# A change to a kernel

A Trainium2 kernel in raw Bass. Each change is traced through the code before it is run; then its result is given, and at the end why.

## The inputs

From the reference program:

~~~python
kernel_name = 'mk_gnn_resnorm_d2_gnn_r32_673f43'
_drawn_inputs = setup_inputs
def setup_inputs(seed: int=0):
    np.random.seed(seed)
    _w = jnp.asarray
    def _rec_inputs():
        import jax
        import jax.numpy as jnp
        _gk = jax.random.key(seed)
        x = 0.5001 + 0.2887 * jax.random.normal(jax.random.fold_in(_gk, 1), (3125, 128), jnp.float32)
        _s = jax.random.randint(jax.random.fold_in(_gk, 2), (50000,), 0, 3125, jnp.int32)
        _d = jax.random.randint(jax.random.fold_in(_gk, 3), (50000,), 0, 3125, jnp.int32)
        _loop = jnp.arange(3125, dtype=jnp.int32)
        src = jnp.concatenate([_s, _d, _loop])
        dst = jnp.concatenate([_d, _s, _loop])
        _o = jnp.argsort(dst, stable=True)
        src = src[_o]
        dst = dst[_o]
        edge_type_9 = jax.random.randint(jax.random.fold_in(_gk, 12), (103125,), 0, 9, jnp.int32)
        return (x, src, dst, edge_type_9)
    x, src, dst, edge_type_9 = _rec_inputs()
    def _L0_gnn_setup():
        import jax, jax.numpy as jnp
        import numpy as np
        N_NODES = 50000
        HIDDEN = 128
        N_REL = 9
        N_LAYERS = 3
        N_EDGES = 18750
        key = jax.random.key(seed)
        k1, k2, k3, k4, k5 = jax.random.split(key, 5)
        edge_index = jax.random.randint(k1, (2, N_EDGES), 0, N_NODES, dtype=jnp.int64 if jax.config.jax_enable_x64 else jnp.int32)
        edge_type = jax.random.randint(k2, (N_EDGES,), 0, N_REL, dtype=edge_index.dtype)
        embeddings = jax.random.uniform(k3, (N_NODES, HIDDEN), dtype=jnp.float32)
        weights = jax.random.uniform(k4, (N_LAYERS, N_REL, HIDDEN, HIDDEN), dtype=jnp.float32)
        biases = jax.random.uniform(k5, (N_LAYERS, N_REL, HIDDEN), dtype=jnp.float32)
        return {'edge_index': edge_index, 'edge_type': edge_type, 'embeddings': embeddings, 'weights': weights, 'biases': biases}
    _L0_gnn_all = _L0_gnn_setup()
    _L0_gnn_in = {k: v for k, v in _L0_gnn_all.items() if k in ('weights', 'biases')}
    del _L0_gnn_all
    def _L1_gnn_setup():
        import jax, jax.numpy as jnp
        import numpy as np
        N_NODES = 1250
        N_EDGES = 20000
        D_FEAT = 128
        key = jax.random.key(seed)
        k1, k2, k3, k4 = jax.random.split(key, 4)
        x = jax.random.normal(k1, (N_NODES, D_FEAT), dtype=jnp.float32)
        beta = jax.random.uniform(k2, (1,), dtype=jnp.float32)
        row = jax.random.randint(k3, (N_EDGES,), 0, N_NODES)
        col = (row + 1 + jax.random.randint(k4, (N_EDGES,), 0, N_NODES - 1)) % N_NODES
        edge_index = jnp.stack([row, col]).astype(jnp.int64)
        return {'x': x, 'beta': beta, 'edge_index': edge_index}
    _L1_gnn_all = _L1_gnn_setup()
    _L1_gnn_in = {k: v for k, v in _L1_gnn_all.items() if k in ('beta',)}
    del _L1_gnn_all
    return {'x': x, 'src': src, 'dst': dst, 'edge_type_9': edge_type_9, 'L0_gnn_weights': _L0_gnn_in['weights'], 'L0_gnn_biases': _L0_gnn_in['biases'], 'L1_gnn_beta': _L1_gnn_in['beta']}
def setup_inputs(seed=0):
    import zlib
    import numpy as np
    out = dict(_drawn_inputs(seed))
    spreads = {}
    factors = {}
    for name, (base, spread) in spreads.items():
        noise = np.random.default_rng([zlib.crc32(name.encode()), seed]).standard_normal(out[name].shape)
        drawn = base * np.exp(spread * noise) if base else spread * noise
        out[name] = jnp.asarray(drawn.astype(out[name].dtype))
    for name, factor in factors.items():
        out[name] = (out[name] * factor).astype(out[name].dtype)
    return out
~~~

## The kernel

This version passes the check below. Parts that the changes do not touch are left out, as marked.

~~~python
from contextlib import ExitStack
import concourse.bass as bass
from concourse import mybir
F32 = mybir.dt.float32
BF16 = mybir.dt.bfloat16
F16 = mybir.dt.float16
I32 = mybir.dt.int32
I16 = mybir.dt.int16
ALU = mybir.AluOpType
ACT = mybir.ActivationFunctionType
AX = mybir.AxisListType
P = 128
U = 8
HALF = 4
RB = 102
GR = 62
BODY = 24
PAIRS = 8
SLOTS = 4
# ... lines 20 to 24 left out
ROW_BIT = 15
DIGIT = 11
ROW = 12
WHOLE = 1023
def gnn_program(nc, x, src, dst, edge_type, weights, biases, beta, out):
    N, D = x.shape
    E = src.shape[0]
    L, R = weights.shape[0], weights.shape[1]
    NB = -(-N // P)
    NP = NB * P
    LAST = N - (NB - 1) * P
    RF = R * D
    ET = -(-E // (P * U)) * U
# ... lines 38 to 40 left out
    MB = -(-N // RB)
    NK = MB + 1
    PAD_ROW = MB * RB
    NT = -(-((E + MB * (P - 1)) // P) // BODY) * BODY
# ... lines 45 to 47 left out
    LAP = MB - 1
    ROUNDS = GT // GR
    assert GT + LAP <= NT and ROUNDS * GR == GT and GR >= LAP + BODY and NT % PAIRS == 0 and PAIRS % SLOTS == 0
    SLOT_SHIFT = 16
    SLOT_MUL = -(-(1 << SLOT_SHIFT) // GR)
    assert GT * SLOT_MUL < 1 << 24 and all(t * SLOT_MUL >> SLOT_SHIFT == t // GR for t in range(GT))
    HN = -(-MB // SLOTS)
    TC = -(-NT // P)
    PW = P + 32
# ... lines 57 to 63 stand in the diff
    ROW_MUL = -(-(1 << ROW_SHIFT) // RB)
    BLOCK_SHIFT = 10
    NINTH_SHIFT = 13
    NINTH_MUL = -(-(1 << NINTH_SHIFT) // R)
    JB = 5
    JOINT_MUL = -(-(1 << BLOCK_SHIFT) // JB)
    assert PAD_ROW * ROW_MUL < 1 << 24 and all(n * ROW_MUL >> ROW_SHIFT == n // RB for n in range(PAD_ROW + 1))
# ... lines 71 to 75 left out
    G3 = 3 * D
    XC = RF // G3
    XU = 5
# ... lines 79 to 82 left out
    BANKS = -(-NP // 512)
# ... lines 84 to 103 left out
    CW = JB * RB
    assert CG <= 8 - XB and CW <= 512 and SLOTS * D <= 512
    CB = 10
    CR = 5
    CTURNS = -(-NT // CB)
# ... lines 109 to 122 left out
    VW = D + 1
# ... lines 124 to 127 left out
    RING = 38
# ... lines 129 to 132 left out
    counts = nc.dram_tensor("edge_counts", (NB, P, NP), F32, kind="Internal").ap()
    absent = nc.dram_tensor("edge_absent", (NB, P, NP), BF16, kind="Internal").ap()
    with ExitStack() as ctx:
        def sb(name, shape, dt=F32):
            return ctx.enter_context(nc.sbuf_tensor(name, shape, dt))
        def sem(name):
            return ctx.enter_context(nc.semaphore(name))
        nodes = sb("nodes", [P, NB, D + 1])
        wsb = sb("wsb", [P, L * R, D])
        bias = sb("bias", [P, L * RF])
        hB = sb("hB", [P, NP])
        ident = sb("ident", [P, P])
        negi = sb("negi", [P, P], BF16)
        diag = sb("diag", [P, 3 * P], BF16)
        zerob = sb("zerob", [P, 512], BF16)
        ones = sb("ones", [P, P])
        iota_w = sb("iota_w", [P, RB])
        steps_down = sb("steps_down", [P, CG * P], F16)
        x0st = sb("x0st", [P, X0 - 2, 3 * D])
        arrays = sb("arrays", [P, 9, KW])
        gix, b7, tab = (arrays[:, n, :].bitcast(I32) for n in (0, 2, 3))
# ... lines 154 to 159 stand in the diff
        oh = sb("oh", [P, U, P])
        sm = sb("sm", [P, 11, NK])
        smi = sb("smi", [P, 3, NK], I32)
        number = sb("number", [P, TC])
        tilecol = sb("tilecol", [P, TC])
        shiftcol = sb("shiftcol", [P, 1])
        stats = sb("stats", [P, NB, 6])
# ... lines 167 to 169 left out
        overrun = sb("overrun", [P, EARLY + 1])
        again_made = sb("again_made", [P, 2], I32)
        REGION = 26900
        region = sb("region", [P, REGION])
        used = [0]
        def part(words, dt=F32):
            a = region[:, used[0]:used[0] + words]
# ... lines 177 to 186 stand in the diff
        oh_s = part(KR * NT // 2, F16).rearrange("p (u s) -> p u s", u=KR)
        hot_q = part(KR * P // 2, F16).rearrange("p (u q) -> p u q", u=KR)
        pick = part(TC * PW).rearrange("p (c g) -> p c g", c=TC)
        wordt = part(TC * P)
# ... lines 191 to 202 stand in the diff
        hn = part(MB * D)
        grow = part(GR * D)
        xst = part(XU * RF).rearrange("p (u w) -> p u w", u=XU)
        gpair = xst.rearrange("p u w -> p (u w)")[:, 0:NT].bitcast(I32)
        cl = part(CR * CG * P // 2, F16).rearrange("p (u w) -> p u w", u=CR)
        cr = part(CR * CW // 2, F16).rearrange("p (u w) -> p u w", u=CR)
        stage = part(NB * RB)
        mkst = part(NB * RB // 2, BF16)
        assert used[0] <= banks_at_word
        used[0] = 0
# ... lines 213 to 221 left out
        ltri = oh[:, 0, :]
# ... lines 223 to 229 left out
        spare = oh[:, 2:8, :].rearrange("p u d -> p (u d)")
        x0 = [x0st[:, q, :] for q in range(X0 - 2)] + [spare[:, 0:G3], spare[:, G3:2 * G3]]
        iota_r = iota_w[:, 0:RB]
        ps = ctx.enter_context(nc.psum_tensor("ps", [P, 8, 512], F32))
        lane_r = ps[:, 5, 0:RB]
        lane_h = ps[:, 5, RB:RB + CG * P // 2].bitcast(F16)
        assert RB + CG * P // 2 <= 512
# ... lines 237 to 242 stand in the diff
        s_fill = sem("s_fill")
        s_scat = sem("s_scat")
        s_x0t = sem("s_x0t")
        s_x0c = sem("s_x0c")
        s_x0m = sem("s_x0m")
        s_x0e = sem("s_x0e")
        s_x0d = [sem(f"s_x0d{u}") for u in range(X0)]
# ... lines 250 to 285 left out
        s_sh = sem("s_sh")
        s_cl = [sem(f"s_cl{u}") for u in range(3)]
        s_bs = sem("s_bs")
        s_be = sem("s_be")
        s_bw = sem("s_bw")
        s_bv = sem("s_bv")
        s_oe = sem("s_oe")
# ... lines 293 to 298 stand in the diff
                a[0:1, bass.ds(k * n, n)], engines=[eng.engine], min_val=least, max_val=most)[1]
        def sums_at(k):
            return nc.values_load_multi_w_load_instructions(
                blkt[0:1, bass.ds(k * SLOTS, SLOTS)], engines=[mybir.EngineType.DVE], min_val=0, max_val=(MB - 1) * D,
                skip_runtime_bounds_check_because="blkt holds D times a group from 0 to MB - 1, made in this program")[1]
        def steps_at(k):
            both = nc.values_load_multi_w_load_instructions(
# ... lines 306 to 318 left out
        def _(dve):
            steps = [0]
            def step(ins, mark=None):
                steps[0] += 1
                ins.then_inc(s_d, 1)
                dve.wait_ge(s_d, steps[0])
                if mark:
                    marks[mark] = steps[0]
            dve.sem_inc(s_add, 2 * SLOTS)
# ... lines 328 to 334 stand in the diff
            nc_.memset(zerob[:, :], 0.0)
            nc_.memset(nodes[:, :, D:VW], 1.0)
            nc_.memset(big[:, :], BIG)
            step(nc_.memset(tab[:, 0:NT], 0), "filler")
            dve.wait_ge(s_edges, 3 * 48)
# ... lines 340 to 366 stand in the diff
            nc_.tensor_scalar(smi[:, 1, :], smi[:, 1, :], 7, None, ALU.arith_shift_right)
            nc_.tensor_scalar(smi[:, 2, :], smi[:, 0, :], 7, None, ALU.arith_shift_right)
            nc_.tensor_scalar(smi[:, 0, :], smi[:, 0, :], P - 1, None, ALU.bitwise_and)
# ... lines 370 to 408 stand in the diff
            step(nc_.tensor_tensor_reduce(out=sm[:, 9, 0:MB], in0=ident[:, 0:MB], in1=tot[:, 0:MB], scale=1.0,
                                          scalar=0.0, op0=ALU.mult, op1=ALU.add, accum_out=shiftcol[:, 0:1]))
            nc_.tensor_scalar(shiftw, ones[:, :], shiftcol[:, 0:1], None, ALU.mult)
            step(nc_.tensor_tensor_reduce(out=sm[:, 9, :], in0=ident[:, 0:NK], in1=te, scale=1.0, scalar=0.0,
                                          op0=ALU.mult, op1=ALU.add, accum_out=endcol[:, 0:1]))
            step(nc_.tensor_scalar(ends[:, :], te[:, 0:MB], 1.0, None, ALU.add))
            for k in range(EARLY):
                ins = nc_.tensor_scalar(overrun[:, k:k + 1], te[:, REACH[k] - 1:REACH[k]], float(AT_TURN[k] * BODY), None, ALU.is_gt)
            step(ins)
            step(nc_.tensor_reduce(overrun[:, EARLY:EARLY + 1], overrun[:, 0:EARLY], AX.X, ALU.max))
            nc_.tensor_copy(again_made[:, 0:1], overrun[:, EARLY:EARLY + 1])
            nc_.tensor_scalar(again_made[:, 1:2], overrun[:, EARLY:EARLY + 1], float(16 * EARLY), None, ALU.mult)
# ... lines 421 to 427 stand in the diff
            nc_.tensor_scalar(parts[1], posi[:, CP:ET], 7, None, ALU.arith_shift_right)
            nc_.tensor_scalar(parts[2], word[:, CP:ET], DIGIT, None, ALU.arith_shift_right)
            step(nc_.tensor_scalar(parts[3], word[:, CP:ET], (1 << DIGIT) - 1, None, ALU.bitwise_and))
            for n in range(4):
                ins = nc_.tensor_copy(cols[:, 0:4 * EP].rearrange("p (t w) -> p t w", w=4)[:, :, n], parts[n])
            step(ins, "columns")
# ... lines 434 to 436 left out
            def plan(k):
                if k == 0:
                    dve.wait_ge(s_t, 3)
                    for u in range(X0):
                        dve.wait_ge(s_x0d[u], 16 * (-(-(NB * XC - u) // X0)))
# ... lines 442 to 473 left out
            for t in range(EP):
# ... lines 475 to 478 left out
                nc_.tensor_scalar(hot_q[:, k, :], iota_s[:, 0:P], q, None, ALU.is_equal).then_inc(s_hot, 1)
                nc_.tensor_scalar(oh_s[:, k, :], iota_s, c, None, ALU.is_equal).then_inc(s_cell, 1)
# ... lines 481 to 483 left out
            dve.wait_ge(s_put, EP // KS)
            for n in range(2):
                nc_.tensor_copy(wide[:, n * HW:(n + 1) * HW], ps[:, n, 0:HW]).then_inc(s_d, 1)
            steps[0] += 2
            dve.wait_ge(s_d, steps[0])
# ... lines 489 to 499 left out
            def cell_hots(q):
                nc_.tensor_scalar(cl[:, q % CR, :], lane_h, key1[:, q:q + 1], None, ALU.is_equal)
                nc_.tensor_scalar(cr[:, q % CR, :], lane_h[:, 0:CW], key2[:, q:q + 1], None, ALU.is_equal).then_inc(s_co, 1)
# ... lines 503 to 543 left out
            def take_tiles(l, i, cells):
                first = NT * l
                for u in range(BODY):
                    n, t = divmod(u, SLOTS)
                    if t == 0:
                        bs = sums_at(i * (BODY // SLOTS) + n)
                        dve.wait_ge(s_used, (first + i * BODY + u) // SLOTS + 1)
                    one_hot(first + i * BODY + u + U)
                    for q, c in PARTS[u]:
                        if cells and c == 1:
                            dve.wait_ge(s_ct, i * CB + (CB * TURNS * l + q + 1))
                            cell_hots(i * CB + (CB * TURNS * l + q + CR - 1))
                    dve.wait_ge(s_add, i * BODY + (first + u + 2 * SLOTS))
                    h = hn[0:RB, bass.ds(bs[t], D)]
                    nc_.tensor_tensor(h, h, ps[0:RB, 6 + n % 2, t * D:(t + 1) * D], ALU.add).then_inc(s_add, 1)
            turned, made, stored = [0], [0], [0] * XU
            def take_turned(groups, banks, relu=True):
                for j, g in enumerate(range(groups[0], groups[-1] + 1, SLOTS)):
                    lo, hi = g * RB, min(g + SLOTS, groups[-1] + 1) * RB
                    dve.wait_ge(s_tn, turned[0] + 1)
                    summed = ps[:, banks[j % len(banks)], 0:hi - lo]
# ... lines 565 to 570 left out
            def take_made(l, blocks, banks, clear=False):
                for j, (b, c) in enumerate((b, c) for b in blocks for c in range(XC)):
# ... lines 573 to 577 left out
                    dve.wait_ge(s_xm, made[0] + 1)
                    nc_.tensor_tensor(xst[:, u, c * G3:(c + 1) * G3], ps[:, banks[j % len(banks)], 0:G3],
                                      bias[:, l * RF + c * G3:l * RF + (c + 1) * G3], ALU.add).then_inc(s_xe, 1)
# ... lines 581 to 608 left out
            for b in range(0, NB, 4):
                n = min(4, NB - b)
                dve.wait_ge(s_t, T0 + b // 4 + 1)
# ... lines 612 to 630 left out
            for c in range(BANKS):
                dve.wait_ge(s_ut, c + 1)
                nc_.tensor_scalar(hA[:, 512 * c:512 * c + WIDTH[c]], hB[:, 512 * c:512 * c + WIDTH[c]], betab[:, 0:1],
                                  None, ALU.mult).then_inc(s_bt, 1)
            def keep_max(a):
# ... lines 636 to 638 left out
                best = run[:, c % 2, 0:w]
                if j == 0:
                    nc_.tensor_copy(best, ring[:, a % RING, 0:w]).then_inc(s_mx, 1)
                else:
                    dve.wait_ge(s_mx, a)
                    nc_.tensor_tensor(best, best, ring[:, a % RING, 0:w], ALU.max).then_inc(s_mx, 1)
            def find_top(c):
# ... lines 646 to 651 left out
                nc_.tensor_tensor(spread[0:w, 0:n * wide_].rearrange("p (b m) -> p b m", b=n),
                                  ident[0:w, 0:wide_].unsqueeze(1).to_broadcast([w, n, wide_]),
                                  top[0:w, BL * c:BL * c + n].unsqueeze(2).to_broadcast([w, n, wide_]),
                                  ALU.mult).then_inc(s_dg, 1)
            def shifted(b):
# ... lines 657 to 660 left out
                nc_.tensor_tensor(s_, s_, shift[:, c % 2, 0:SW[c]], ALU.add).then_inc(s_bs, 1)
            def weighted(b):
# ... lines 663 to 668 left out
                nc_.scalar_tensor_tensor(out=e, in0=e, scalar=1.0, in1=ct[:, k % 3, j % JL, 0:SW[c]],
                                         op0=ALU.min, op1=ALU.mult).then_inc(s_bw, 1)
# ... lines 671 to 673 left out
            def finish(c, part_):
                w, b0, n = SR[c], BL * c, SB[c]
                if part_:
                    dve.wait_ge(s_d, outs[0])
# ... lines 678 to 680 left out
                elif part_ == 1:
# ... lines 682 to 686 left out
                    ins.then_inc(s_d, 1)
                    outs[0] = steps[0]
                    dve.sem_inc(s_oe, 1)
# ... lines 690 to 700 left out
                ins.then_inc(s_d, 1)
# ... lines 702 to 734 left out
            dve.wait_ge(s_d, outs[0])
# ... lines 736 to 740 left out
            dve.wait_ge(s_a, 3)
            step(nc_.reciprocal(mv[:, NF:NB, 1], mv[:, NF:NB, 1]))
            normed(NF, SR[FULL_C]).then_inc(s_res, 1)
        @block.sync
        def _(sp):
            sp.wait_ge(s_d, marks["cleared"])
            for a, t in ((src, srci), (dst, dsti), (edge_type, typei)):
# ... lines 748 to 761 stand in the diff
            sp.dma_start(cells, tab[:, 0:NT]).then_inc(s_fill, 16)
            xv = [a.rearrange("(n r) d -> n r d", r=R) for a in xts]
            for q in range(NB * XC):
                b, c = q // XC, q % XC
                sp.wait_ge(s_x0e, q + 1)
                sp.dma_start(xv[0][b * P:(b + 1) * P, 3 * c:3 * c + 3, :],
                             x0[q % X0].rearrange("p (r d) -> p r d", r=3)).then_inc(s_x0d[q % X0], 16)
            sp.wait_ge(s_d, marks["columns"])
            sp.wait_ge(s_scat, 16 * CP)
            sp.dma_start(tab[:, 0:NT], cells).then_inc(s_srt, 16)
            given = [0]
            def store(l, b, cond=None):
                given[0] += XC
                sp.wait_ge(s_xe, given[0])
                sp.dma_start(xv[l][b * P:(b + 1) * P, :, :],
                             xst[:, b % XU, :].rearrange("p (r d) -> p r d", r=R), cond=cond).then_inc(s_xd[b % XU], 16)
            def pass_on(l):
                for t in range(GT):
                    sp.wait_ge(s_g[t % GR], 16 * (ROUNDS * l + t // GR + 1))
                    sp.sem_inc(s_seq, 1)
                    if l < L - 1 and t in STORE_AT:
                        store(l + 1, STORE_AT[t])
            sp.wait_ge(s_d, marks["ends"])
# ... lines 785 to 792 left out
            for u in range(XU):
                sp.wait_ge(s_xd[u], 16 * ALL_STORES * (L - 1))
            sp.wait_ge(s_cst, 32 * CG * MB)
            def load_absent(k):
                if k >= 3:
                    sp.wait_ge(s_pa, JL * (k - 2))
# ... lines 799 to 802 left out
            def load_counts(k):
                if k >= 3:
                    sp.wait_ge(s_bw, JL * (k - 2))
# ... lines 806 to 811 left out
            sp.wait_ge(s_d, marks["added"])
# ... lines 813 to 820 left out
            for i in range(XN):
                sp.wait_ge(s_res, i + 1)
                lo, hi = i * XU, min((i + 1) * XU, NB - 1)
                sp.dma_start(out[lo * P:hi * P, :].rearrange("(b p) d -> p b d", p=P),
                             fin[:, lo:hi, :]).then_inc(s_out, 16)
            sp.dma_start(out[(NB - 1) * P:N, :], fin[0:LAST, NB - 1, :]).then_inc(s_out, 16)
            sp.wait_ge(s_out, 16 * (XN + 1))
        @block.gpsimd
        def _(pool):
            nc_ = pool
            nc_.memset(ident[:, :], 0.0).then_inc(s_pool, 1)
            nc_.memset(ltri, 1.0).then_inc(s_pool, 1)
            nc_.memset(ones[:, :], 1.0).then_inc(s_pool, 1)
            nc_.memset(diag[:, :], 0.0).then_inc(s_pool, 1)
            nc_.iota(iota_w[:, :], pattern=[[1, RB]], base=0, channel_multiplier=0,
                     allow_small_or_imprecise_dtypes=True).then_inc(s_pool, 1)
            nc_.iota(iota_s, pattern=[[1, NT]], base=0, channel_multiplier=0,
                     allow_small_or_imprecise_dtypes=True).then_inc(s_pool, 1)
            nc_.iota(steps_down[:, :].rearrange("p (b m) -> p b m", m=P), pattern=[[P, CG], [0, P]], base=0, channel_multiplier=1,
                     allow_small_or_imprecise_dtypes=True).then_inc(s_pool, 1)
            nc_.iota(number[:, :], pattern=[[P, TC]], base=0, channel_multiplier=1,
                     allow_small_or_imprecise_dtypes=True).then_inc(s_pool, 1)
            pool.wait_ge(s_pool, 8)
            nc_.affine_select(out=ident[:, :], in_=ident[:, :], compare_op=ALU.not_equal, fill=1.0, base=0,
                              pattern=[[-1, P]], channel_multiplier=1).then_inc(s_pool, 1)
            nc_.affine_select(out=ltri, in_=ltri, compare_op=ALU.is_gt, fill=0.0, base=0,
                              pattern=[[1, P]], channel_multiplier=-1).then_inc(s_pool, 1)
            pool.wait_ge(s_pool, 10)
# ... lines 849 to 855 stand in the diff
                pool.indirect_dma_start(
                    out=table, out_offset=bass.IndirectOffsetOnAxis(ap=pay[:, t, 1:2], axis=0),
                    in_=pay[:, t, 0:1], in_offset=None).then_inc(s_scat, 16)
            pool.wait_ge(s_d, marks["rows"])
            again = values_of(pool, again_made, 1, 16 * EARLY, 1)[0]
            for l in range(L):
                if l == 0:
                    for u in range(X0):
                        pool.wait_ge(s_x0d[u], 16 * (-(-(NB * XC - u) // X0)))
# ... lines 865 to 867 left out
                for t in range(GT):
                    last = t + SLOTS - 1 - GR + LAP
                    if t % SLOTS == 0 and t + SLOTS - 1 >= GR:
                        pool.wait_ge(s_used, NT // SLOTS * l + last // SLOTS + 1)
                    pool.indirect_dma_start(
                        out=grow[:, t % GR * D:(t % GR + 1) * D], out_offset=None, in_=xts[l],
                        in_offset=bass.IndirectOffsetOnAxis(ap=gix[:, t:t + 1], axis=0),
# ... lines 875 to 910 stand in the diff
            for n in range(2):
                pe.matmul(ps[:, 5 + n, 0:HW], ones[0:MB - 1, :], past_t[0:MB - 1, n * HW:(n + 1) * HW],
                          start=True, stop=True)
            for n in range(2):
                pe.matmul(ps[:, 4 + 3 * n, 0:HW], shiftw[0:MB - 1, :], past_t[0:MB - 1, n * HW:(n + 1) * HW],
                          start=True, stop=True)
            for c in range(TC):
                w = min(P, NT - P * c)
                mm = pe.matmul(ps[0:w, 4, HW + c:HW + c + 1], past_t[0:MB - 1, P * c:P * c + w], shiftcol[0:MB - 1, 0:1],
                               start=True, stop=True)
            mm.then_inc(s_t, 1)
            def turn(source, ready=None):
                for b in range(NB):
                    if ready and b % 4 == 0:
                        ready(b // 4)
# ... lines 926 to 932 stand in the diff
            for t in range(EP):
                k = t % KR
                pe.wait_ge(s_scaled, t + 1)
                pe.wait_ge(s_cell, t + 1)
                for d in range(2):
                    for n in range(2):
                        mm = pe.matmul(ps[:, 2 * d + n, 0:HW], oh_q[:, k, d, :],
                                       oh_s[:, k, n * HW:(n + 1) * HW], start=False, stop=False,
                                       skip_group_check=True)
                if t % KS == KS - 1:
                    mm.then_inc(s_put, 1)
            for n in range(2):
                pe.matmul(ps[:, 4 + n, :], zerob[:, 0:P], zerob[:, :], start=True, stop=False, skip_group_check=True)
            pe.wait_ge(s_d, marks["words"])
            for c in range(TC):
                w = min(P, NT - P * c)
                mm = pe.transpose(ps[0:w, 6 + c // 4, c % 4 * P:(c % 4 + 1) * P], wide[:, P * c:P * c + w], ident[:, :])
                if c % 4 == 3 or c == TC - 1:
                    mm.then_inc(s_wt, 1)
            for c in range(TC):
# ... lines 953 to 955 left out
                for lo, hi in ((SLO[c], min(SHI[c], 512)), (max(SLO[c], 512), SHI[c])):
                    if lo < hi:
                        mm = pe.matmul(ps[:, 4 + lo // 512, lo % 512:lo % 512 + hi - lo], wordt[0:w, P * c:P * c + P],
                                       pick[0:w, c, lo - SLO[c]:hi - SLO[c]], start=False, stop=False,
                                       skip_group_check=True)
            mm.then_inc(s_pt, 1)
            pe.wait_ge(s_d, marks["rows"])
# ... lines 963 to 967 left out
            def use_tiles(l, i, cells):
                first = NT * l
                for u in range(BODY):
# ... lines 971 to 975 left out
                    if t == 0:
                        reg_wait(pe, s_seq, (due[u % PAIRS // SLOTS] & WHOLE) + GT * l)
                        pe.wait_ge(s_oh, i * (BODY // SLOTS) + (first // SLOTS + n + 1))
                        pe.wait_ge(s_add, i * BODY + (first + u + SLOTS))
                    mm = pe.matmul(ps[0:RB, 6 + n % 2, t * D:(t + 1) * D], oh[:, u % U, 0:RB], grow[:, bass.ds(at[u % PAIRS], D)],
                                   start=True, stop=True)
                    if t == SLOTS - 1:
                        mm.then_inc(s_used, 1)
                    for q, c in PARTS[u] if cells else ():
# ... lines 985 to 988 left out
                        mm = pe.matmul(ps[:, c, 0:CW], cl[:, q % CR, c * P:(c + 1) * P], cr[:, q % CR, :],
                                       start=False, stop=False, skip_group_check=True)
                        if c == CG - 1:
                            mm.then_inc(s_ct, 1)
            def turn_steps():
                for b in range(CG):
                    mm = pe.transpose(ps[:, 5, RB + b * P // 2:RB + (b + 1) * P // 2].bitcast(BF16),
                                      steps_down[:, b * P:(b + 1) * P].bitcast(BF16), diag[:, P:2 * P])
                mm.then_inc(s_ln, 1)
            turn_steps()
            turned, made = [0], [0]
            def turn_sums(groups, banks, added):
                pe.wait_ge(s_add, added + 2 * SLOTS)
                if made[0]:
                    pe.wait_ge(s_xe, made[0])
                first = turned[0]
                for j, lo in enumerate(range(groups[0], groups[-1] + 1, SLOTS)):
                    if j >= len(banks):
                        pe.wait_ge(s_feat, first + j - len(banks) + 1)
                    for t, b in enumerate(range(lo, min(lo + SLOTS, groups[-1] + 1))):
                        mm = pe.transpose(ps[:, banks[j % len(banks)], t * RB:(t + 1) * RB], hn[0:RB, b * D:(b + 1) * D],
                                          ident[0:RB, 0:RB])
                    mm.then_inc(s_tn, 1)
                    turned[0] += 1
                pe.wait_ge(s_feat, turned[0])
            def make_x(l, blocks, banks):
                first = made[0]
                for j, (b, c) in enumerate((b, c) for b in blocks for c in range(XC)):
                    if j >= len(banks):
                        pe.wait_ge(s_xe, first + j - len(banks) + 1)
# ... lines 1019 to 1022 left out
            for l in range(L):
                if l:
# ... lines 1025 to 1028 left out
                    pe.wait_ge(s_xe, made[0])
                    turn_steps()
                full = min(TURNS, CTURNS - TURNS * l)
                for i in range(0, TURNS):
                    if l < L - 1 and i in AT_TURN:
# ... lines 1034 to 1036 left out
                        pe.wait_ge(s_xe, made[0])
                    use_tiles(l, i, i < full)
            pe.wait_ge(s_cz, CG + CG * MB)
            turn_sums(range(MB), ALL_BANKS, NT * L)
            turn(lambda b: hB[:, b * P:(b + 1) * P])
            pe.wait_ge(s_d, marks["added"])
            turn(lambda b: unit[:, b, :], lambda c: pe.wait_ge(s_un, min(XN, (4 * c + 3) // XU + 1)))
            def scores(a):
# ... lines 1045 to 1048 left out
                elif a == NB:
                    pe.wait_ge(s_bt, BANKS)
# ... lines 1051 to 1059 left out
            def turn_max(c):
                w = SR[c]
                pe.wait_ge(s_mx, NB * (c + 1))
                for t in range(SB[c]):
                    mm = pe.transpose(ps[0:w, 6, t * P:(t + 1) * P], run[:, c % 2, t * P:t * P + w], ident[:, :])
                mm.then_inc(s_tr, 1)
# ... lines 1066 to 1069 left out
            def weigh(b):
# ... lines 1071 to 1078 left out
                for t in range(SB[c]):
                    mm = pe.matmul(ps[0:w, 4 + c % 2, t * VW:(t + 1) * VW], ring[:, b % RING, t * P:t * P + w],
                                   nodes[:, j, :], start=False, stop=(j == NB - 1), skip_group_check=True)
                mm.then_inc(s_bv, 1)
# ... lines 1083 to 1093 left out
        def _(act):
            def copy_turned(c):
                act.wait_ge(s_x0t, c + 1)
                n = min(4, NB - 4 * c)
                act.copy(hB[:, 4 * c * P:(4 * c + n) * P], ps[:, 2 + c % 2, 0:n * P]).then_inc(s_x0c, 1)
            copy_turned(0)
            for q in range(NB * XC):
                if q % (4 * XC) == 0 and q // (4 * XC) + 1 < BANKS:
                    copy_turned(q // (4 * XC) + 1)
                act.wait_ge(s_x0m, q + 1)
                if q >= X0:
                    act.wait_ge(s_x0d[q % X0], 16 * (q // X0))
                act.copy(x0[q % X0], ps[:, 4 + q % 4, 0:G3]).then_inc(s_x0e, 1)
            for t in range(EP):
# ... lines 1108 to 1111 left out
                for d in range(2):
                    ins = act.activation(oh_q[:, k, d, :], hot_q[:, k, :], ACT.Copy,
                                         scale=cols[:, 4 * t + 2 + d:4 * t + 3 + d])
# ... lines 1115 to 1122 left out
            act.wait_ge(s_d, marks["ends"])
# ... lines 1124 to 1134 left out
            for b in range(MB):
# ... lines 1136 to 1139 left out
                for c in range(CG):
# ... lines 1141 to 1144 left out
                    else:
                        act.sem_inc(s_cz, 1)
                act.activation(mkst, stage, ACT.Relu, bias=big[:, 0:1], scale=-BIG).then_inc(s_cm, 1)
                rows = slice(b * RB, (b + 1) * RB)
                act.wait_ge(s_cm, b + 1)
                for n, (a, t) in enumerate(((counts, stage), (absent, mkst))):
                    for c in range(CG):
                        if n or c:
                            act.wait_ge(s_cst, 16 * (2 * CG * b + CG * n + c))
                        act.dma_start(a[c * JB:(c + 1) * JB, :, rows].rearrange("j p m -> p j m"),
                                      t[:, CW * c:CW * (c + 1)].rearrange("p (j m) -> p j m", m=RB)).then_inc(s_cst, 16)
            act.wait_ge(s_d, marks["var0"])
            act.activation(sm[:, 9:11, 0:NB], sm[:, 9:11, 0:NB], ACT.Sqrt).then_inc(s_a, 1)
            act.wait_ge(s_d, marks["lengths"])
# ... lines 1159 to 1163 left out
            for c in range(BANKS):
                act.wait_ge(s_t, 3 + 7 + c + 1)
                act.copy(hB[:, 512 * c:512 * c + WIDTH[c]], ps[:, c, 0:WIDTH[c]]).then_inc(s_ut, 1)
# ... lines 1167 to 1183 left out
            act.wait_ge(s_d, marks["var2"])
            act.activation(mv[:, 0:NF, 1], mv[:, 0:NF, 1], ACT.Sqrt).then_inc(s_a, 1)
            act.wait_ge(s_d, marks["var3"])
# ... lines 1187 to 1204 left out
~~~

## The check

Each version is built for the chip and then run in the instruction-level simulator with its race detector on. The run must end, and the outputs must be finite and agree with the reference within bounds. A version can fail by a data race, a semaphore race, a deadlock, NaN or inf, wrong values, a read of memory that it has not written, or a refusal by the build. The simulator fills memory that was never written with NaN and refuses most reads of bytes that still belong to an earlier tile. The race detector takes semaphore waits and drains, with what follows from them, as order. Queue order serves between TensorE's matmuls and transposes, except in the row-tile case below; on another engine it does not order a compute instruction's write after an earlier compute instruction's read, whatever the distance. It also counts as data races, when nothing orders them, two engines on one PSUM bank and 32-partition quadrant, reads included; two matmuls from different row tiles of one tiling mode into one bank and quadrant; and two Pool instructions in which different Q7 cores both read or both write the same 16 partitions, the cores being counted from each operand's start partition. A wait on an engine's compute instruction covers its earlier compute instructions. Most reads of SBUF or PSUM bytes last written under another tensor's name are refused, padding included.

## Change 1, to the kernel above

~~~diff
--- before.py
+++ after.py
@@ -57,7 +57,7 @@
     SLO = [max(0, P * c - 32) for c in range(TC)]
     SHI = [min(GT, P * c + P) for c in range(TC)]
     assert LAP <= 32
-    CP = 304
+    CP = 332
     EP = ET - CP
     HW = NT // 2
     ROW_SHIFT = 19
@@ -154,6 +154,7 @@
         rowf, wide, blk, key1, key2 = (arrays[:, n, :] for n in (1, 4, 5, 6, 7))
         blkt = arrays[:, 8, :].bitcast(I32)
         endcol = sb("endcol", [P, 1])
+        basecol = sb("basecol", [P, 1])
         ends = sb("ends", [P, MB], I32)
         betab = sb("betab", [P, 1])
         big = sb("big", [P, 1])
@@ -177,10 +178,19 @@
             used[0] += words
             assert used[0] <= REGION, used[0]
             return a if dt == F32 else a.bitcast(dt)
+        HALF_ET = ET // 2
+        RAISE = float(1 << 17)
+        assert NK == 32 and NT * P < 1 << 17 and HALF_ET <= 512 and max(CP, EP) <= 512
         eq = part(NK * ET // 2, BF16).rearrange("p (b t) -> p b t", b=NK)
-        cum = part(NK * ET // 2, I16).rearrange("p (b t) -> p b t", b=NK)
-        pay = part(CP * 2, I32).rearrange("p (t w) -> p t w", w=2)
-        iota_s = part(NT // 2, F16)
+        counted, summed = part(ET), part(ET)
+        base_i, digit_i = part(ET, I32), part(ET, I32)
+        base_h = part(ET // 2, F16)
+        choose = part(NK * P // 2, F16).rearrange("p (b m) -> p b m", b=NK)
+        raised, ltri_up = part(P), part(P // 2, BF16)
+        unit_cols = part(48, BF16)
+        twice, chosen, tot_diag = part(NK), part(NK), part(NK)
+        bias_d = part(RF)
+        bias_x = [part(RF // 2, BF16) for _ in range(3)]
         used[0] = MB * D
         cols = part(EP * 4)
         oh_q = part(KR * P, F16).rearrange("p (u d q) -> p u d q", u=KR, d=2)
@@ -191,12 +201,16 @@
         HALF_TURNS = CTURNS // 2
         late_banks = part(HALF_TURNS * ROW, I32)
         banks_at_word = used[0] - HALF_TURNS * ROW
-        assert used[0] <= NK * ET and 2 * HALF_TURNS == CTURNS and HW == HALF_TURNS * CB
+        pay = part(CP * 2, I32).rearrange("p (t w) -> p t w", w=2)
+        iota_s = part(NT // 2, F16)
+        assert 2 * HALF_TURNS == CTURNS and HW == HALF_TURNS * CB
         banks_due = [a.rearrange("p (k w) -> p k w", w=ROW)[:, :, 0:CB]
                      for a in (b7[:, 0:HALF_TURNS * ROW], late_banks)]
         keyb = blk[:, 0:ET // 2].bitcast(BF16)
         pos, posi, word = key1[:, 0:ET], blkt[:, 0:ET], key2[:, 0:ET].bitcast(I32)
         most = max(CP, EP)
+        best = (pos, rowf[:, 0:ET])
+        bias_t, ones_3 = bias[:, 0:RF // 2].bitcast(BF16), bias[:, RF // 2:RF // 2 + P // 2].bitcast(BF16)
         tmps = (blk[:, 0:most], wide[:, 0:most], rowf[:, 0:most], tab[:, 0:most].bitcast(F32))
         srci, dsti, typei = key1[:, 0:ET].bitcast(I32), key2[:, 0:ET].bitcast(I32), b7[:, 0:ET]
         used[0] = 0
@@ -237,6 +251,10 @@
         s_edges = sem("s_edges")
         s_const = sem("s_const")
         s_pool = sem("s_pool")
+        s_bias = sem("s_bias")
+        s_eq = sem("s_eq")
+        s_bk = sem("s_bk")
+        s_bm = sem("s_bm")
         s_d = sem("s_d")
         s_a = sem("s_a")
         s_t = sem("s_t")
@@ -293,6 +311,7 @@
         s_res = sem("s_res")
         s_out = sem("s_out")
         marks = {}
+        UNITS, CONSTANTS, BIAS_PARTS = 15, 21, 33
         block = ctx.enter_context(nc.Block())
         def values_of(eng, a, k, most, n, least=0):
             return nc.values_load_multi_w_load_instructions(
@@ -328,7 +347,6 @@
             dve.sem_inc(s_ct, 1)
             dve.sem_inc(s_cz, CG)
             nc_ = dve
-            nc_.memset(bias[:, 0:RF], 0.0)
             nc_.memset(srci[:, REST:ET], PAD_ROW)
             nc_.memset(dsti[:, REST:ET], 0)
             step(nc_.memset(typei[:, REST:ET], 0), "cleared")
@@ -340,27 +358,19 @@
             step(nc_.tensor_scalar(posi, srci, float(ROW_MUL), None, ALU.mult))
             step(nc_.tensor_scalar(posi, posi, ROW_SHIFT, None, ALU.arith_shift_right))
             step(nc_.tensor_copy(keyb, posi))
-            step(nc_.tensor_scalar(posi, posi, float(MB - 1), -float(RB), ALU.min, ALU.mult))
-            step(nc_.tensor_tensor(posi, srci, posi, ALU.add))
-            step(nc_.scalar_tensor_tensor(out=word, in0=dsti, scalar=float(R), in1=typei,
-                                          op0=ALU.mult, op1=ALU.add))
-            step(nc_.scalar_tensor_tensor(out=word, in0=posi, scalar=float(1 << ROW_BIT), in1=word,
-                                          op0=ALU.mult, op1=ALU.add))
-            step(nc_.tensor_scalar(word, word, 1.0, None, ALU.add))
             for b in range(NK):
-                ins = nc_.tensor_scalar(eq[:, b, :], keyb, float(b), None, ALU.is_equal)
-            step(ins)
-            eqf = eq.rearrange("p b t -> p (b t)")
-            step(nc_.tensor_tensor_scan(cum.rearrange("p b t -> p (b t)"), eqf, eqf, 0.0,
-                                        ALU.add, ALU.bypass))
-            last, cnt, prev, pre, tot, til, te, ts, off = (sm[:, i, :] for i in range(9))
-            step(nc_.tensor_copy(last, cum[:, :, ET - 1]))
-            step(nc_.memset(prev[:, 0:1], 0.0))
-            step(nc_.tensor_copy(prev[:, 1:NK], last[:, 0:NK - 1]))
-            step(nc_.tensor_tensor(cnt, last, prev, ALU.subtract), "counts")
+                nc_.tensor_scalar(eq[:, b, :], keyb, float(b), None, ALU.is_equal).then_inc(s_eq, 1)
+            tot, til, te, ts, off = (sm[:, i, :] for i in range(4, 9))
+            H = 2 * NK
+            dve.wait_ge(s_pool, CONSTANTS)
+            dve.wait_ge(s_t, 1)
+            nc_.tensor_copy(counted[0:H, 0:HALF_ET], ps[0:H, 0, 0:HALF_ET])
+            step(nc_.tensor_copy(counted[0:H, HALF_ET:ET], ps[0:H, 1, 0:HALF_ET]))
+            step(nc_.tensor_tensor_scan(summed[0:H, :], counted[0:H, :], counted[0:H, :], 0.0, ALU.add, ALU.bypass))
+            step(nc_.tensor_scalar(tot_diag[0:NK, :], ident[0:NK, 0:NK], summed[0:NK, ET - 1:ET], None, ALU.mult), "counts")
+            step(nc_.tensor_tensor(counted[0:H, :], summed[0:H, :], counted[0:H, :], ALU.subtract))
             dve.wait_ge(s_t, 2)
-            step(nc_.tensor_copy(pre, ps[:, 0, 0:NK]))
-            step(nc_.tensor_copy(tot, ps[:, 1, 0:NK]), "totals")
+            step(nc_.tensor_copy(tot, ps[:, 0, 0:NK]))
             step(nc_.tensor_tensor_scan(til, tot, tot, 0.0, ALU.add, ALU.bypass))
             nc_.tensor_scalar(smi[:, 1, :], til, float(P - 1), None, ALU.add)
             step(nc_.tensor_tensor(smi[:, 0, :], til, tot, ALU.subtract))
@@ -370,39 +380,43 @@
             step(nc_.tensor_scalar(tot, tot, 1.0, None, ALU.min))
             step(nc_.tensor_tensor(til, smi[:, 1, :], smi[:, 2, :], ALU.subtract))
             step(nc_.tensor_tensor(til, til, tot, ALU.mult))
-            nc_.tensor_tensor(pre, pre, smi[:, 0, :], ALU.add)
             step(nc_.tensor_tensor_scan(te, til, til, 0.0, ALU.add, ALU.bypass))
             step(nc_.tensor_tensor(ts, te, til, ALU.subtract))
-            step(nc_.scalar_tensor_tensor(out=off, in0=ts, scalar=float(P), in1=pre, op0=ALU.mult,
+            step(nc_.scalar_tensor_tensor(out=off, in0=ts, scalar=float(P), in1=smi[:, 0, :], op0=ALU.mult,
                                           op1=ALU.add))
-            step(nc_.tensor_tensor(off, off, prev, ALU.subtract))
-            step(nc_.tensor_scalar(off, off, -1.0, None, ALU.add))
-            step(nc_.memset(pos, 0.0))
-            def place(lo, n):
-                def term(b):
-                    nc_.scalar_tensor_tensor(out=tmps[b % 3][:, 0:n], in0=cum[:, b, lo:lo + n],
-                                             scalar=off[:, b:b + 1], in1=eq[:, b, lo:lo + n],
-                                             op0=ALU.add, op1=ALU.mult).then_inc(s_d, 1)
-                    steps[0] += 1
-                term(0)
+            step(nc_.tensor_tensor_reduce(out=sm[0:H, 9, :], in0=twice[0:H, :], in1=off[0:H, :], scale=1.0, scalar=0.0,
+                                          op0=ALU.mult, op1=ALU.add, accum_out=basecol[0:H, 0:1]))
+            step(nc_.tensor_scalar(base_i[0:H, :], counted[0:H, :], basecol[0:H, 0:1], None, ALU.add))
+            nc_.tensor_scalar(digit_i[0:NK, :], base_i[0:NK, :], DIGIT, None, ALU.arith_shift_right)
+            step(nc_.tensor_scalar(digit_i[NK:H, :], base_i[NK:H, :], (1 << DIGIT) - 1, None, ALU.bitwise_and))
+            step(nc_.tensor_copy(base_h[0:H, :], digit_i[0:H, :]), "bases")
+            step(nc_.tensor_scalar(posi, posi, float(MB - 1), -float(RB), ALU.min, ALU.mult))
+            step(nc_.tensor_tensor(posi, srci, posi, ALU.add))
+            step(nc_.scalar_tensor_tensor(out=word, in0=dsti, scalar=float(R), in1=typei,
+                                          op0=ALU.mult, op1=ALU.add))
+            step(nc_.scalar_tensor_tensor(out=word, in0=posi, scalar=float(1 << ROW_BIT), in1=word,
+                                          op0=ALU.mult, op1=ALU.add))
+            step(nc_.tensor_scalar(word, word, 1.0, None, ALU.add))
+            def place(lo, n, first):
                 for b in range(NK):
-                    before = steps[0]
-                    if b + 1 < NK:
-                        term(b + 1)
-                    dve.wait_ge(s_d, before)
-                    nc_.tensor_tensor(pos[:, lo:lo + n], pos[:, lo:lo + n], tmps[b % 3][:, 0:n],
-                                      ALU.add).then_inc(s_d, 1)
-                    steps[0] += 1
-                dve.wait_ge(s_d, steps[0])
-                step(nc_.tensor_copy(posi[:, lo:lo + n], pos[:, lo:lo + n]))
-            place(0, CP)
+                    k = first + b
+                    a, made = best[b % 2][:, lo:lo + n], ps[:, b % 2, 0:n]
+                    dve.wait_ge(s_bk, k + 1)
+                    if b < 2:
+                        nc_.tensor_copy(a, made).then_inc(s_bm, 1)
+                    else:
+                        dve.wait_ge(s_bm, k - 1)
+                        nc_.tensor_tensor(a, a, made, ALU.max).then_inc(s_bm, 1)
+                dve.wait_ge(s_bm, first + NK)
+                step(nc_.tensor_tensor(pos[:, lo:lo + n], pos[:, lo:lo + n], best[1][:, lo:lo + n], ALU.max))
+                step(nc_.tensor_scalar(posi[:, lo:lo + n], pos[:, lo:lo + n], -RAISE, None, ALU.add))
+            place(0, CP, 0)
             ti, tj = (t.bitcast(I32)[:, 0:CP] for t in tmps[0:2])
             step(nc_.tensor_scalar(ti, posi[:, 0:CP], P - 1, None, ALU.bitwise_and))
             step(nc_.tensor_scalar(tj, posi[:, 0:CP], 7, None, ALU.arith_shift_right))
             nc_.tensor_copy(pay[:, :, 0], word[:, 0:CP])
             step(nc_.scalar_tensor_tensor(out=pay[:, :, 1], in0=ti, scalar=float(NT), in1=tj,
                                           op0=ALU.mult, op1=ALU.add), "cells")
-            dve.wait_ge(s_pool, 13)
             late = sm[:, 10, :]
             step(nc_.tensor_tensor(late, ts, smi[:, 2, :], ALU.subtract))
             step(nc_.tensor_tensor(tot[:, 0:MB], late[:, 1:NK], late[:, 0:MB], ALU.subtract))
@@ -421,7 +435,7 @@
             step(nc_.memset(ends[:, MB - 1:MB], CQ + 1), "ends")
             past_t = gix[:, 0:NT].bitcast(F32)
             step(nc_.tensor_scalar(past_t, iota_s, endcol[:, 0:1], None, ALU.is_ge), "past")
-            place(CP, EP)
+            place(CP, EP, NK)
             dve.wait_ge(s_fill, 16)
             parts = [t.bitcast(I32)[:, 0:EP] for t in tmps]
             nc_.tensor_scalar(parts[0], posi[:, CP:ET], P - 1, None, ALU.bitwise_and)
@@ -748,14 +762,12 @@
                 for lo, hi in ((0, 112), (112, FULL)):
                     sp.dma_start(t[lo:hi, :], a[lo * ET:hi * ET].rearrange("(p t) -> p t", t=ET)).then_inc(s_edges, 16)
                 sp.dma_start(t[FULL:P, 0:REST], a[FULL * ET:E].rearrange("(p t) -> p t", p=1)).then_inc(s_edges, 16)
+            sp.dma_start(bias[:, :], biases.rearrange("l r f -> (l r f)").partition_broadcast(P)).then_inc(s_bias, 16)
             sp.dma_start(nodes[:, 0:NB - 1, 0:D],
                          x[0:(NB - 1) * P, :].rearrange("(b p) d -> p b d", p=P)).then_inc(s_const, 16)
             sp.dma_start(nodes[0:LAST, NB - 1, 0:D], x[(NB - 1) * P:N, :]).then_inc(s_const, 16)
             sp.dma_start(nodes[LAST:P, NB - 1, 0:D], x[0:P - LAST, :]).then_inc(s_const, 16)
             sp.dma_start(wsb[:, :, :], weights.rearrange("l r e f -> e (l r) f")).then_inc(s_const, 16)
-            sp.dma_start(bias[0:1, 0:RF], biases[0:1].rearrange("l r f -> l (r f)")).then_inc(s_const, 16)
-            sp.dma_start(bias[:, RF:L * RF],
-                         biases[1:L].rearrange("l r f -> (l r f)").partition_broadcast(P)).then_inc(s_const, 16)
             sp.dma_start(betab[:, :], beta.partition_broadcast(P)).then_inc(s_const, 16)
             sp.wait_ge(s_d, marks["filler"])
             cells = table.rearrange("(p t) w -> p (t w)", p=P)
@@ -849,7 +861,36 @@
             nc_.tensor_scalar(negi[:, :], ident[:, :], -1.0, None, ALU.mult).then_inc(s_pool, 1)
             nc_.tensor_copy(diag[:, P:2 * P], ident[:, :]).then_inc(s_pool, 1)
             pool.wait_ge(s_pool, 12)
-            pool.sem_inc(s_pool, 1)
+            done = [12]
+            def finished(ins):
+                done[0] += 1
+                ins.then_inc(s_pool, 1)
+                pool.wait_ge(s_pool, done[0])
+            finished(nc_.memset(unit_cols[:, :], 0.0))
+            for n in (NK - 1, 2 * NK - 1):
+                finished(nc_.memset(unit_cols[:, n:n + 1], 1.0))
+            assert done[0] == UNITS
+            finished(nc_.tensor_tensor(twice[0:2 * NK, :], ident[0:2 * NK, 0:NK], ident[0:2 * NK, NK:2 * NK], ALU.add))
+            finished(nc_.tensor_scalar(raised[:, :], ident[:, :], RAISE, None, ALU.mult))
+            finished(nc_.tensor_tensor(ltri_up[:, :], raised[:, :], ltri, ALU.add))
+            finished(nc_.tensor_scalar(chosen[0:NK, :], twice[0:NK, :], float(1 << DIGIT), None, ALU.mult))
+            finished(nc_.tensor_copy(chosen[NK:2 * NK, :], twice[NK:2 * NK, :]))
+            finished(nc_.tensor_copy(choose[0:2 * NK, :, :],
+                                     chosen[0:2 * NK, :].unsqueeze(2).to_broadcast([2 * NK, NK, P])))
+            assert done[0] == CONSTANTS
+            pool.wait_ge(s_bias, 16)
+            H3 = 3 * NK
+            finished(nc_.tensor_copy(bias_x[0][0:H3, :], bias[0:H3, 0:RF]))
+            finished(nc_.tensor_tensor(bias_d[0:H3, :], bias[0:H3, 0:RF], bias_x[0][0:H3, :], ALU.subtract))
+            finished(nc_.tensor_copy(bias_x[1][0:H3, :], bias_d[0:H3, :]))
+            finished(nc_.tensor_tensor(bias_d[0:H3, :], bias_d[0:H3, :], bias_x[1][0:H3, :], ALU.subtract))
+            finished(nc_.tensor_copy(bias_x[2][0:H3, :], bias_d[0:H3, :]))
+            for n in range(3):
+                finished(nc_.tensor_copy(bias_t[n * NK:(n + 1) * NK, :], bias_x[n][n * NK:(n + 1) * NK, :]))
+            finished(nc_.memset(ones_3[0:H3, :], 0.0))
+            for n in range(3):
+                finished(nc_.memset(ones_3[n * NK:n * NK + 1, :], 1.0))
+            assert done[0] == BIAS_PARTS
             pool.wait_ge(s_fill, 16)
             pool.wait_ge(s_d, marks["cells"])
             for t in range(CP):
@@ -875,36 +916,53 @@
                     ).then_inc(s_g[t % GR], 16)
         @block.tensor
         def _(pe):
-            pe.wait_ge(s_pool, 13)
-            pe.wait_ge(s_const, 112)
-            def count_edges():
-                pe.wait_ge(s_d, marks["counts"])
-                pe.matmul(ps[:, 0, 0:NK], ltri, sm[:, 1, :], start=True, stop=True).then_inc(s_t, 1)
-                pe.matmul(ps[:, 1, 0:NK], ones[:, :], sm[:, 1, :], start=True, stop=True).then_inc(s_t, 1)
+            pe.wait_ge(s_pool, UNITS)
+            for b in range(NK):
+                pe.wait_ge(s_eq, b + 1)
+                for n in range(2):
+                    mm = pe.matmul(ps[0:2 * NK, n, 0:HALF_ET], unit_cols[:, NK - 1 - b:3 * NK - 1 - b],
+                                   eq[:, b, n * HALF_ET:(n + 1) * HALF_ET], start=b == 0, stop=b == NK - 1)
+            mm.then_inc(s_t, 1)
+            pe.wait_ge(s_d, marks["counts"])
+            pe.matmul(ps[:, 0, 0:NK], ones[0:NK, :], tot_diag[0:NK, :], start=True, stop=True).then_inc(s_t, 1)
+            def bucket(lo, n, b, k):
+                if b == 0:
+                    pe.wait_ge(s_d, marks["bases"])
+                if k >= 2:
+                    pe.wait_ge(s_bm, k - 1)
+                pe.matmul(ps[:, b % 2, 0:n], ltri_up[:, :], eq[:, b, lo:lo + n], start=True, stop=False)
+                pe.matmul(ps[:, b % 2, 0:n], choose[0:2 * NK, b, :], base_h[0:2 * NK, lo:lo + n],
+                          start=False, stop=True).then_inc(s_bk, 1)
             def turn_nodes(c):
                 if c >= 2:
                     pe.wait_ge(s_x0c, c - 1)
                 for b in range(4 * c, min(4 * c + 4, NB)):
                     mm = pe.transpose(ps[:, 2 + c % 2, (b % 4) * P:(b % 4 + 1) * P], nodes[:, b, 0:D], ident[:, :])
                 mm.then_inc(s_x0t, 1)
-            def first_x(b):
-                pe.wait_ge(s_x0c, b // 4 + 1)
-                for c in range(XC):
-                    q = b * XC + c
-                    if q >= 4:
-                        pe.wait_ge(s_x0e, q - 3)
-                    pe.matmul(ps[:, 4 + q % 4, 0:G3], ones[:, :], bias[:, c * G3:(c + 1) * G3],
-                              start=True, stop=False)
-                    pe.matmul(ps[:, 4 + q % 4, 0:G3], hB[:, b * P:(b + 1) * P],
-                              wsb[:, 3 * c:3 * c + 3, :].rearrange("p r d -> p (r d)"),
-                              start=False, stop=True).then_inc(s_x0m, 1)
+            def first_x(q):
+                b, c = divmod(q, XC)
+                if c == 0 and b % 4 == 0 and b // 4 + 1 < BANKS:
+                    turn_nodes(b // 4 + 1)
+                if c == 0:
+                    pe.wait_ge(s_x0c, b // 4 + 1)
+                if q >= 4:
+                    pe.wait_ge(s_x0e, q - 3)
+                pe.matmul(ps[:, 4 + q % 4, 0:G3], ones_3[0:3 * NK, :], bias_t[0:3 * NK, c * G3:(c + 1) * G3],
+                          start=True, stop=False)
+                pe.matmul(ps[:, 4 + q % 4, 0:G3], hB[:, b * P:(b + 1) * P],
+                          wsb[:, 3 * c:3 * c + 3, :].rearrange("p r d -> p (r d)"),
+                          start=False, stop=True).then_inc(s_x0m, 1)
+            for b in range(NK):
+                bucket(0, CP, b, b)
+            pe.wait_ge(s_const, 80)
+            pe.wait_ge(s_pool, BIAS_PARTS)
             turn_nodes(0)
-            for b in range(NB):
-                if b % 4 == 0 and b // 4 + 1 < BANKS:
-                    turn_nodes(b // 4 + 1)
-                if b == 12:
-                    count_edges()
-                first_x(b)
+            for b in range(NK):
+                bucket(CP, EP, b, NK + b)
+                if b % 2:
+                    first_x(b // 2)
+            for q in range(NK // 2, NB * XC):
+                first_x(q)
             pe.wait_ge(s_x0e, NB * XC)
             pe.wait_ge(s_d, marks["past"])
             past_t = gix[:, 0:NT].bitcast(F32)
@@ -926,7 +984,6 @@
                     mm = pe.transpose(ps[:, b // 4, (b % 4) * P:(b % 4 + 1) * P], source(b), ident[:, :])
                     if b % 4 == 3 or b == NB - 1:
                         mm.then_inc(s_t, 1)
-            pe.wait_ge(s_d, marks["totals"])
             for c in range(4):
                 pe.matmul(ps[:, c, :], zerob[:, 0:P], zerob[:, :], start=True, stop=False,
                           skip_group_check=True)
~~~

### Trace

1. Hunks in order.
 - `CP` goes 304 to 332, so `EP` goes 504 to 476.
 - `basecol` is new.
 - `cum` goes; `counted` through `bias_x` come into `region`; `pay` and `iota_s` move behind `late_banks`; the bound `used[0] <= NK * ET` goes.
 - `best`, `bias_t` and `ones_3` are views of `pos`, `rowf` and `bias`.
 - Semaphores `s_bias`, `s_eq`, `s_bk`, `s_bm`; constants 15, 21, 33.
 - DVE: the bias memset goes; counting now comes from PSUM banks 0 and 1; `place` takes bucket maxima from banks 0 and 1.
 - SP: one bias DMA on `s_bias`; `s_const` has two DMAs fewer.
 - Pool: constants and the bf16 split of the bias.
 - PE: counting, `bucket`, interleaved `first_x`; the wait on `marks["totals"]` before the zeroing of banks 0 to 3 goes.

2. Sizes. N=3125, E=103125, so NB=25, MB=31, NK=32, ET=808, NT=840, HW=420, XC=3, HALF_ET=404. All asserts in the new line hold: 840*128=107520 is below 131072, and 476 is at most 512.

3. Does the region layout overlap badly? `eq` takes words 0..12928, then 4*808, 404, 2048, 128, 64, 48, 96, 1152, 1728, ending at 21828. Second layout: 3968 + 1904 + 612*KR + 1120 + 896 + 504 = 8392 + 612*KR, where `pay` starts. KR is left out, but the before version bounds it: 8504 + 612*KR <= 25856 gives KR <= 28. The third layout ends at 24364 (CG taken as 25/5 = 5) and must fit under 8000 + 612*KR, giving KR >= 27. With 28, `pay` is 25528..26192 and `iota_s` 26192..26612, under 26900; with 27 they start at 24916. Both lie past 21828, so `iota_s`, written by Pool at the start, is not overwritten by `summed` or the rest. `banks_at_word` is 25024 or 24412, still at least 24364. Closed.

4. Does EP=476 divide by KS? KS is left out; 476 = 17*28, and both 504 and 476 are multiples of 28. The deciding line is not printed, so nothing rests on it.

5. Counting. `unit_cols` has ones in columns 31 and 63; the slice begins at 31-b, so they land at rows b and 32+b. For b=0 the slice is 31..95, for b=31 it is 0..64, both inside 96. Each bank has its own `start=b == 0`. `pe.wait_ge(s_eq, b + 1)` covers each read of `eq`; `s_t` reaches 1 after the last matmul. DVE copies banks 0 and 1 after `dve.wait_ge(s_t, 1)`. PE rewrites bank 0 only after `marks["counts"]`, past both copies. Sums are small integers, exact.

6. Totals and base. `ones[0:NK]` times the diagonal gives every partition each bucket's total. `counted` becomes an exclusive prefix, and `basecol` picks off[r % 32] through `twice`. The base splits as 2048*hi + lo; hi is at most 52 and lo at most 2047, both exact in fp16, as is 2048 in `choose`. `digit_i[NK:H]` reads and writes from partition 32, the same quadrant. DVE reads `ident` and `twice` after `s_pool` 21, and 12+1+2=15, +6=21, +12=33 agree with the constants.

7. `bucket` value: earlier partitions in the bucket, plus 131072 if the edge is of bucket b, plus the base. A wrong bucket stays below 131072, so the max picks the right one; subtracting RAISE restores the position. bf16 holds 131072 and 1. Values stay under 2^24.

8. `first_x`: K=96 rows; `ones_3` is one at rows 0, 32, 64, and `bias_t` there holds high, middle and low parts. `bias` columns 0..640 are reused, while layers 1 and 2 read from column 1152. Pool waits for `s_bias` and after every instruction; PE waits for `BIAS_PARTS`. `s_const`: five DMAs, 80, as `pe.wait_ge(s_const, 80)` asks. Any other waiter on `s_const` would be in lines left out.

9. Can the bucket chain deadlock? First place: k=0 and 1 need only "bases"; k=2 needs `s_bm` 1, the copy of k=0; k=31 needs 30. Second place: k=32 needs 31, k=33 needs 32, and k=34 needs 33, which DVE raises after "past". Nothing printed between the two places on DVE waits for PE. `first_x(b // 2)` waits for ACT and the x0 DMAs, which wait on neither place. No cycle in the printed lines.

10. Who orders the reuse of banks 0 and 1 after the second place? PE issues k=62 (b=30, bank 0) after `s_bm` >= 61 and k=63 (b=31, bank 1) after `s_bm` >= 62. A count of 62 means DVE finished k=0..61. The DVE reads for k=62, `nc_.tensor_tensor(a, a, made, ALU.max)` on `ps[:, 0, 0:476]`, and for k=63 on bank 1 are covered by no `s_bm` wait in `bucket`.

11. Followed forward on PE: `first_x(q)` for q=16..74, waiting on `s_x0c` and `s_x0e`; then `pe.wait_ge(s_x0e, NB * XC)`; then `pe.wait_ge(s_d, marks["past"])`; matmuls into banks 4 to 7; then `for c in range(4): pe.matmul(ps[:, c, :], zerob...)`. "past" is stepped before `place(CP, EP, NK)`, so that wait says nothing about k=62 and 63. The line numbers around the hunks leave no unseen PE line between "past" and the zeroing.

12. Is there an indirect edge? ACT's x0 loop waits on `s_x0t`, `s_x0m` and `s_x0d`; SP's x0 loop waits on `s_x0e`, after the early "filler". Neither waits on DVE's second place. The loop that waits for `s_scaled` and `s_cell` comes only after the zeroing. So the PE write of bank 0 and the DVE read of k=62 have no order, and likewise bank 1 with k=63.

13. Does timing excuse it? About 59 `first_x` rounds lie between, so the read probably ends first and values stay right. The Trainium skill's PSUM page says that TensorE and VectorE must be kept apart by semaphore per bank and quadrant, since nothing arbitrates. The check counts unordered accesses as a race whatever the distance.

14. Remaining places. `cols`, `oh_s` and `hot_q` overwrite `eq`, `choose` and the `bias_x` parts, but DVE has by then waited for `s_bk` 64, and PE before that for `s_pool` 33, so those are ordered. Banks 2 and 3 were read by ACT before the awaited `s_x0e`.

15. Weighing. Arithmetic, space and operand shapes hold as far as printed. The one fault found is the zeroing of banks 0 and 1, unordered with DVE's last two bucket reads on every schedule; it is met before any output. The forecast is a data race.

Verdict before the run: it fails with a data race (chance of passing: 9 in 100).

### Result

The version failed with a data race.

~~~text
PsumBankConflict: PSUM bank conflict (core 0): PE WRITE(ps) and the earlier DVE READ(ps) both use PSUM bank 0, partitions 0-31, and nothing orders them: the earlier instruction is DVE instruction #157 and engine PE is only synchronized with DVE instructions through #156.
Prior Instruction I-376 : DVE TensorTensor wait:S[s_bm]>=61 out=[dt.float32@arrays_set+5516:[[7776, 128], [1, 476]]] in=[dt.float32@arrays_set+5516:[[7776, 128], [1, 476]], dt.float32@ps_set:[[4096, 128], [1, 476]]] op=AluOpType.max  update:S[s_bm]++1
Current Instruction I-45396 :  PE Matmult out=[dt.float32@ps_set:[[4096, 128], [1, 512]]] in=[dt.bfloat16@zerob_set:[[512, 128], [1, 512]], dt.bfloat16@zerob_set:[[512, 128], [1, 128]]] start_tensor_calc=True stop_tensor_calc=False tile_size=(128, 128) tile_position=(0, 0) 
~~~

## Trying a fix

Steps 10 to 12 already found this. DVE instruction #157, waiting `s_bm`>=61, is the k=62 `ALU.max` over 476 columns of bank 0; PE's knowledge ends at #156, which is k=61. Bank 1 has the same gap with k=63, so one wait for all 2*NK=64 counts is needed.

~~~diff
--- before.py
+++ after.py
@@ -985,4 +985,5 @@
                     if b % 4 == 3 or b == NB - 1:
                         mm.then_inc(s_t, 1)
+            pe.wait_ge(s_bm, 2 * NK)
             for c in range(4):
                 pe.matmul(ps[:, c, :], zerob[:, 0:P], zerob[:, :], start=True, stop=False,
~~~

The two places raise `s_bm` 32 times each, so 64 is reached exactly and covers k=62 and k=63 before banks 0 and 1 are zeroed. DVE needs only `s_bk` 64 for that, and PE issued every bucket earlier, so no cycle arises. The remaining risk is a second fault in the rest of the program, such as a region reuse or a wait in the left-out lines, because the run stopped before any output. Chance of passing: 84 in 100.

The patched version passed the check.

The run confirms that one wait for all 64 counts suffices in the simulator; the patched version was not run on a chip. It cures the fault: both last reads now come before the zeroing. It gives up only the overlap of those two maxima with the zeroing, banks 2 and 3 included, which did not need the wait. That bank 1 needs count 64 follows from the code, since no run tested it alone. No other printed place needs mending.

## Why change 1 failed

The rule is that a PSUM write by one engine needs an ordering edge after another engine's read of the same bank and quadrant. It comes from the stated check and the Trainium skill's PSUM page, by which the chip neither arbitrates nor stalls. In the kernel before the change, `pe.wait_ge(s_d, marks["totals"])` stood before this zeroing and covered DVE's reads of banks 0 and 1. A chip could collide, but 60 `first_x` rounds lie between, so a collision there is improbable.

The trace in hindsight. The forecast was right, and by the real cause. Steps 10 to 12 decided it. The message confirms the read in bank 0; the one in bank 1 follows from the same code and was not reported by itself. Step 11's "`first_x(q)` for q=16..74" leaves out q = 15, issued after the last bucket by `if b % 2: first_x(b // 2)`, so 60 rounds follow k = 63. Step 3 rested on bounds for KR and an assumed CG, and steps 4 and 8 left KS and any other `s_const` waiters open, since those lines are not printed. The patched version passed with all of these unchanged, so none of them hid a fault that the check finds.

To carry over. When one engine writes PSUM banks after a loop in which another engine read them, above all where a change deletes the wait that stood between, check that the writer's waits, directly or through other engines, cover the last reads of the loop. A two-bank handshake such as this one leaves the final two uncovered.
